# A change to a kernel

A Trainium2 kernel in raw Bass. Each change is traced through the code before it is run; then its result is given, and at the end why.

## The inputs

From the reference program:

~~~python
kernel_name = 'mk_xattn_seq_d4_seqx_r4_3f62eb'
~~~

The reference program's inputs, by name, type and shape:

~~~text
x: float32 [8, 512, 256]
ctx_768: float32 [8, 64, 192]
L0_xattn_Wq1: float32 [256, 1024]
L0_xattn_Wk1: float32 [256, 1024]
L0_xattn_Wv1: float32 [256, 1024]
L0_xattn_Wo1: float32 [1024, 256]
L0_xattn_bo1: float32 [256]
L0_xattn_Wq2: float32 [256, 1024]
L0_xattn_Wk2: float32 [192, 1024]
L0_xattn_Wv2: float32 [192, 1024]
L0_xattn_Wo2: float32 [1024, 256]
L0_xattn_bo2: float32 [256]
L0_xattn_Wp: float32 [256, 2048]
L0_xattn_bp: float32 [2048]
L0_xattn_W2: float32 [1024, 256]
L0_xattn_b2: float32 [256]
L0_xattn_g1: float32 [256]
L0_xattn_be1: float32 [256]
L0_xattn_g2: float32 [256]
L0_xattn_be2: float32 [256]
L0_xattn_g3: float32 [256]
L0_xattn_be3: float32 [256]
L1_xattn_pre_w1: float32 [192, 256]
L1_xattn_pre_w2: float32 [256, 256]
L1_xattn_norm_w: float32 [4, 256]
L1_xattn_in_proj_w: float32 [4, 1024, 256]
L1_xattn_conv_w: float32 [4, 512, 4]
L1_xattn_conv_b: float32 [4, 512]
L1_xattn_x_proj_w: float32 [4, 48, 512]
L1_xattn_dt_proj_w: float32 [4, 512, 16]
L1_xattn_dt_proj_b: float32 [4, 512]
L1_xattn_A_log: float32 [4, 512, 16]
L1_xattn_D_param: float32 [4, 512]
L1_xattn_out_proj_w: float32 [4, 256, 512]
L1_xattn_final_norm_w: float32 [256]
L2_xattn_ln1_w: float32 [256]
L2_xattn_ln1_b: float32 [256]
L2_xattn_ln2_w: float32 [192]
L2_xattn_ln2_b: float32 [192]
L2_xattn_ln3_w: float32 [256]
L2_xattn_ln3_b: float32 [256]
L2_xattn_Wq: float32 [256, 256]
L2_xattn_Wkv: float32 [192, 512]
L2_xattn_Wproj: float32 [256, 256]
L2_xattn_bproj: float32 [256]
L2_xattn_W1: float32 [256, 1024]
L2_xattn_b1: float32 [1024]
L2_xattn_W2: float32 [1024, 256]
L2_xattn_b2: float32 [256]
L3_xattn_Wq: float32 [256, 256]
L3_xattn_bq: float32 [256]
L3_xattn_Wk: float32 [256, 192]
L3_xattn_bk: float32 [256]
L3_xattn_Wv: float32 [256, 192]
L3_xattn_bv: float32 [256]
L3_xattn_Wd: float32 [256, 256]
L3_xattn_bd: float32 [256]
L3_xattn_g_q: float32 [256]
L3_xattn_be_q: float32 [256]
L3_xattn_g_kv: float32 [192]
L3_xattn_be_kv: float32 [192]
~~~

## The kernel

This version passes the check below. Parts that the changes do not touch are left out, as marked.

~~~python
from contextlib import ExitStack
import concourse.bass as bass
from concourse import mybir
F32 = mybir.dt.float32
ALU = mybir.AluOpType
ACT = mybir.ActivationFunctionType
AX = mybir.AxisListType
P = 128
B, T, D, DC = 8, 512, 256, 192
PRE, S1 = 64, 576
KD = D // P
M = 64
# ... lines 13 to 18 stand in the diff
CROWS = (P, DC - P)
VEC_SIZES = [
    ("bo1", 2), ("bo2", 2), ("bp", 16), ("b2_0", 2), ("g1", 2), ("be1", 2), ("g2", 2), ("be2", 2), ("g3", 2), ("be3", 2),
    ("final", 2),
    ("l1w", 2), ("l1b", 2), ("l2w", 2), ("l2b", 2), ("l3w", 2), ("l3b", 2), ("bproj", 2), ("b1", 8), ("b2_2", 2),
    ("bq", 2), ("bk", 2), ("bv", 2), ("bd", 2), ("gq", 2), ("beq", 2), ("gkv", 2), ("bekv", 2),
# ... lines 25 to 31 left out
class Count:
    def __init__(self, n=0):
        self.before, self.n = 0, n
    def __call__(self, ahead=0):
        return self.before + (self.n + ahead)
    def add(self, k=1):
        self.n += k
    def round(self, i, share, start=0):
        self.before, self.n = i * share + start, 0
class Core:
    def __init__(self, nc, ctx, dram):
        self.nc, self.ctx, self.dram = nc, ctx, dram
        sb = lambda name, shape: ctx.enter_context(nc.sbuf_tensor(name, shape, F32))
        self.X = sb("X", [P, KD, B, S1])
        self.C = sb("C", [P, 2, B * M])
        self.vec = sb("vec", [P, NVEC])
        self.ident = sb("ident", [P, P])
        self.mean_d = sb("mean_d", [P, P])
        self.mean_c = sb("mean_c", [P, P])
        self.weights = [sb("weights0", [P, 8192]), sb("weights1", [P, 8192])]
        self.work = sb("work", [P, 25728])
        self.banks = ctx.enter_context(nc.psum_tensor("banks", [P, 8, 512], F32))
        self.lane_v, self.lane_s = self.banks[:, 6, :], self.banks[:, 7, :]
# ... lines 55 to 61 stand in the diff
    def sem(self, name):
        return self.ctx.enter_context(self.nc.semaphore(name))
    def v(self, name, j=0, n=1):
        at = VEC[name][0] + j
        return self.vec[:, at:at + n]
# ... lines 67 to 75 left out
def wview(core, side, at, rows, n):
    return core.weights[side][:, at:at + rows * n].rearrange("p (k n) -> p k n", k=rows)
class Lanes:
    def __init__(self, core, stage):
        self.v_full, self.v_free = core.sem(f"{stage}_v_full"), core.sem(f"{stage}_v_free")
        self.s_full, self.s_free = core.sem(f"{stage}_s_full"), core.sem(f"{stage}_s_free")
class Norm:
    def __init__(self, core, stage):
        self.squared = core.sem(f"{stage}_squared")
        self.rstd = core.sem(f"{stage}_rstd")
        self.scaled = core.sem(f"{stage}_scaled")
        self.ready = core.sem(f"{stage}_normed")
def load_weights(e, core, side, parts):
    for at, src in parts:
        rows, cols = src.shape
        full = rows // P
# ... lines 92 to 100 left out
def norm_mean_pe(e, core, ln, V, x, mean, N):
    e.wait_ge(ln.v_free, V())
    for k, (r, ap) in enumerate(x):
        mm = e.matmul(core.lane_v[:, 0:N], mean[0:r, :], ap, start=(k == 0), stop=(k == len(x) - 1))
    mm.then_inc(ln.v_full, 1)
    V.add()
def norm_variance_pe(e, core, nm, ln, S, n, x, mean, squared, N):
    e.wait_ge(ln.s_free, S())
    e.wait_ge(nm.squared, n + 1)
    for k, (r, _) in enumerate(x):
        mm = e.matmul(core.lane_s[:, 0:N], mean[0:r, :], squared[0:r, k, :], start=(k == 0), stop=(k == len(x) - 1))
    mm.then_inc(ln.s_full, 1)
    S.add()
def norm_centre_dve(e, core, ln, V, x, centred, N):
    e.wait_ge(ln.v_full, V(1))
    for k, (r, ap) in enumerate(x):
        last = e.tensor_tensor(centred[0:r, k, :], ap, core.lane_v[0:r, 0:N], ALU.subtract)
    last.then_inc(ln.v_free, 1)
    V.add()
def norm_scale_dve(e, core, nm, ln, s_done, rows, centred, std, out, g):
    e.wait_ge(ln.s_free, s_done)
    for k, r in enumerate(rows):
        last = e.scalar_tensor_tensor(out=out[0:r, k, :], in0=centred[0:r, k, :], scalar=core.v(g, k)[0:r, :],
                                      in1=std[0:r, :], op0=ALU.mult, op1=ALU.mult)
    last.then_inc(nm.scaled, 1)
def norm_square_act(e, nm, ln, v_done, rows, centred, squared):
    e.wait_ge(ln.v_free, v_done)
    for k, r in enumerate(rows):
        last = e.activation(squared[0:r, k, :], centred[0:r, k, :], ACT.Square)
    last.then_inc(nm.squared, 1)
def norm_root_act(e, core, nm, ln, S, n, std, N):
    lane = core.lane_s[:, 0:N]
    e.wait_ge(ln.s_full, S(1))
    e.activation(lane, lane, ACT.Ln, bias=core.eps[:]).then_inc(nm.rstd, 1)
    e.wait_ge(nm.rstd, n + 1)
    e.activation(std, lane, ACT.Exp, scale=-0.5).then_inc(ln.s_free, 1)
    S.add()
def norm_bias_act(e, core, nm, n, rows, out, be):
    e.wait_ge(nm.scaled, n + 1)
    for k, r in enumerate(rows):
        last = e.activation(out[0:r, k, :], out[0:r, k, :], ACT.Identity, bias=core.v(be, k)[0:r, :])
    last.then_inc(nm.ready, 1)
def norm_pe(e, core, nm, ln, V, S, n, x, mean, squared, N):
    norm_mean_pe(e, core, ln, V, x, mean, N)
    norm_variance_pe(e, core, nm, ln, S, n, x, mean, squared, N)
def norm_dve(e, core, nm, ln, V, S, n, x, centred, std, out, g, N):
    norm_centre_dve(e, core, ln, V, x, centred, N)
    S.add()
    norm_scale_dve(e, core, nm, ln, S(), [r for r, _ in x], centred, std, out, g)
def norm_act(e, core, nm, ln, V, S, n, rows, centred, squared, std, out, be, N):
    V.add()
    norm_square_act(e, nm, ln, V(), rows, centred, squared)
    norm_root_act(e, core, nm, ln, S, n, std, N)
    norm_bias_act(e, core, nm, n, rows, out, be)
def batches(e, body):
    with e.Fori(0, B - 1) as b:
        body(b, True)
    body(B - 1, False)
# ... lines 159 to 165 left out
PAIRS = H0 // 2
def self_attention(core):
    at = 0
    normed, at = core.area(at, KD, T)
    centred, at = core.area(at, KD, T)
    squared, at = core.area(at, KD, T)
    std, at = core.area(at, T)
    q, at = core.area(at, 8, T)
    k_, at = core.area(at, 8, T)
    v_, at = core.area(at, 4, INNER)
    probs, at = core.area(at, 4, 2, T)
    probsT, at = core.area(at, 2, 4, T)
    nmax, at = core.area(at, 4, 2)
    sums, at = core.area(at, 4, 2)
    rsum, at = core.area(at, 4, 2)
    wq, wk, wv, wo = (wview(core, 0, 2048 * j, 2 if j < 3 else 8, INNER if j < 3 else D) for j in range(4))
    ln, nm = Lanes(core, "self"), Norm(core, "self")
    s_full = core.sem("self_scores")
    nmax_ready = core.sem("self_nmax")
    exp_done = core.sem("self_exp")
    rsum_ready = core.sem("self_rsum")
    p_ready = core.sem("self_probs")
    t_full = core.sem("self_t_full")
    tv_free, ts_free = core.sem("self_tv_free"), core.sem("self_ts_free")
    x_in = lambda b: [(P, core.X[:, k, b, PRE:S1]) for k in range(KD)]
    rows = [P] * KD
    MEAN_HEAD, VARIANCE_HEAD = 4, 8
    V_SHARE, S_SHARE = 12 + PAIRS // 2 + 1 + 2, 12 + PAIRS // 2 + 1
    v_done = lambda b: b * V_SHARE + (1 + 12 + MEAN_HEAD // 4 + 1)
    s_done = lambda b: b * S_SHARE + (1 + 12 + VARIANCE_HEAD // 4 + 1)
    with core.nc.Block() as block:
        @block.sync
        def _(e):
            d = core.dram
            load_weights(e, core, 1, [(0, d["L0_xattn_Wq2"]), (2048, d["L0_xattn_Wk2"]), (4096, d["L0_xattn_Wv2"]),
                                      (6144, d["L0_xattn_Wo2"])])
# ... lines 202 to 390 left out
        def _(e):
            with e.Fori(0, B) as b:
                for n in range(H0 * UNITS):
                    slot = n % (2 * UNITS)
                    e.wait_ge(rsum_ready, b * (H0 * UNITS) + (n + 1))
                    e.tensor_tensor(probs[:, slot], probs[:, slot], rsum[:, slot, :].unsqueeze(2).to_broadcast([P, 2, T]), ALU.mult) \
                        .then_inc(p_ready, 1)
def lanes_of(core, ln, V, S):
    return ((core.lane_v, ln.v_free, ln.v_full, V), (core.lane_s, ln.s_free, ln.s_full, S))
def norm_context(core, nth, g, be, out, squared, std):
    ln, nm = core.context_lanes, core.context_norm
# ... lines 402 to 406 left out
        def _(e):
            norm_pe(e, core, nm, ln, *counts(), nth, x, core.mean_c, squared, N)
        @block.vector
        def _(e):
            norm_dve(e, core, nm, ln, *counts(), nth, x, out, std, out, g, N)
        @block.scalar
        def _(e):
            e.preload_act_table_set("natural_log_exp_and_others")
            norm_act(e, core, nm, ln, *counts(), nth, CROWS, out, squared, std, out, be, N)
def cross_attention(core, name, side, weights, heads, width, norm, bias, ctx_norm, prefetch):
# ... lines 417 to 419 left out
    QT = T // P
    at = 0
    normed, at = core.area(at, KD, T)
    centred, at = core.area(at, KD, T)
    squared, at = core.area(at, KD, T)
    std, at = core.area(at, T)
    q, at = core.area(at, tiles, T)
    mixed, at = core.area(at, tiles, T)
    probs, at = core.area(at, QT, heads * M)
    probsT, at = core.area(at, chunks, T)
    kblk, at = core.area(at, tiles, hpt * M)
    vblk, at = core.area(at, chunks, P)
    kmask, at = core.area(at, hpt, M)
    vmask, at = core.area(at, per_tile, P)
    ctx2, at = core.area(at, 2, 2, M)
    rowmax, at = core.area(at, QT, heads)
    rowsum, at = core.area(at, QT, heads)
    if ctx_norm:
        context, at = core.area(at, 2, B * M)
        norm_context(core, 0, ctx_norm[0], ctx_norm[1], context, squared, std)
    else:
        context = core.C
    wq, wk, wv, wo = (wview(core, side, c, r, n) for c, r, n in weights)
    ln, nm = Lanes(core, name), Norm(core, name)
    masks_ready, vmask_ready = core.sem(f"{name}_kmask"), core.sem(f"{name}_vmask")
    ctx_ready = core.sem(f"{name}_ctx_ready")
    s_full = core.sem(f"{name}_scores")
    max_done, shifted = core.sem(f"{name}_max"), core.sem(f"{name}_shifted")
    exp_done = core.sem(f"{name}_exp")
    sum_done, rsum_ready = core.sem(f"{name}_sum"), core.sem(f"{name}_rsum")
    p_ready = core.sem(f"{name}_probs")
    t_full = core.sem(f"{name}_t_full")
    tv_free, ts_free = core.sem(f"{name}_tv_free"), core.sem(f"{name}_ts_free")
    V_GROUPS = inner // 512 if inner > 512 else 1
    v_cols = inner // V_GROUPS
    V_SHARE, S_SHARE = 1 + 1 + V_GROUPS + tiles + 2, 1 + tiles
    BEFORE = 1 + 1 + V_GROUPS
    v_start = lambda b: b * V_SHARE + (BEFORE - KD) if not isinstance(b, int) or b > 0 else BEFORE
    v_done = lambda b: v_start(b) + (tiles // 2 + 1)
    s_done = lambda b: b * S_SHARE + (1 + tiles // 2 + 1)
    v_round = lambda V, b: V.round(b, V_SHARE, BEFORE - KD) if not isinstance(b, int) or b > 0 else V.round(0, V_SHARE, BEFORE)
    rows = [P] * KD
    T_BANK = (4, 0, 2, 4)
    banks = core.banks
    out_bank = lambda m: ((core.lane_v, banks[:, 0, :]), (core.lane_s, banks[:, 1, :]))[m % 2][m // 2 % 2]
    k_bank, v_bank = banks[:, 2, :], (banks[:, 3, :], banks[:, 4, :])
    x_in = lambda b: [(P, core.X[:, k, b, PRE:S1]) for k in range(KD)]
    with core.nc.Block() as block:
        @block.sync
        def _(e):
            prefetch(e)
# ... lines 471 to 479 left out
            def bring_context(b):
                for j in range(2):
                    for k, r in enumerate(CROWS):
                        own = context[0:r, k, bass.ts(b, M)]
                        last = e.tensor_tensor(ctx2[0:r, k, j, :], own, core.one[0:r, 0:1].to_broadcast([r, M]), ALU.mult)
                last.then_inc(ctx_ready, 1)
# ... lines 486 to 607 left out
            def residual(b, m):
                e.wait_ge(ln.v_full, V(1))
                x = core.X[:, m, b, PRE:S1]
                e.scalar_tensor_tensor(out=x, in0=core.lane_v, scalar=core.v(bias, m), in1=x, op0=ALU.add, op1=ALU.add) \
                    .then_inc(ln.v_free, 1)
                V.add()
# ... lines 614 to 688 left out
def feed_forward(core, name, side, w1, w2, norm, b1, b2, gated, prefetch):
    at = 0
    normed, at = core.area(at, KD, T)
    centred, at = core.area(at, KD, T)
    squared, at = core.area(at, KD, T)
    std, at = core.area(at, T)
    hidden, at = core.area(at, 8, T)
    gate, at = core.area(at, 2, T)
    ln, nm = Lanes(core, name), Norm(core, name)
    gelu_done = core.sem(f"{name}_gelu")
    V_SHARE, S_SHARE = (1 + 8 + 2, 1 + 8) if gated else (1 + 4 + 2, 1 + 4)
    x_in = lambda b: [(P, core.X[:, k, b, PRE:S1]) for k in range(KD)]
    if gated:
        groups = [g for m in range(8) for g in ((1, 8 + m), (0, m))]
    else:
        groups = [(m % 2, m) for m in range(8)]
    nth = lambda i: sum(which == groups[i][0] for which, _ in groups[:i])
    bank = lambda i: core.banks[:, 2 * groups[i][0] + nth(i) % 2, :]
    MEAN_AT, VARIANCE_AT = len(groups) // 4, len(groups) // 2
    before = lambda lane, i: sum(which == lane for which, _ in groups[:i])
    v_done = lambda b: b * V_SHARE + (1 + before(0, MEAN_AT) + 1)
    s_done = lambda b: b * S_SHARE + (1 + before(1, VARIANCE_AT) + 1)
    rows = [P] * KD
    with core.nc.Block() as block:
        @block.sync
        def _(e):
            prefetch(e)
        @block.tensor
        def _(e):
# ... lines 718 to 720 left out
            def body(b, more):
                V.round(b, V_SHARE, 1)
                S.round(b, S_SHARE, 1)
                lanes = lanes_of(core, ln, V, S)
                e.wait_ge(nm.ready, b + 1)
                for i, (which, m) in enumerate(groups):
# ... lines 727 to 730 left out
                    _, free, full, c = lanes[which]
# ... lines 732 to 748 left out
        def _(e):
            V, S = Count(), Count()
            norm_dve(e, core, nm, ln, V, S, 0, x_in(0), centred, std, normed, norm[0], T)
            def body(b, more):
# ... lines 753 to 770 left out
                if more:
                    e.wait_ge(ln.s_full, S())
# ... lines 773 to 781 left out
        def _(e):
# ... lines 783 to 785 left out
            def body(b, more):
                V.round(b, V_SHARE, 1)
                S.round(b, S_SHARE, 1)
                for i, (which, m) in enumerate(groups):
# ... lines 790 to 796 left out
                    if which == 1:
                        e.wait_ge(ln.s_full, S(1))
# ... lines 799 to 804 left out
                        e.activation(to, bank(i), ACT.Gelu, bias=core.v(b1, m)).then_inc(ln.s_free, 1)
# ... lines 806 to 814 left out
def feed_forward_0(core):
    d = core.dram
    feed_forward(core, "ff0", 0, wview(core, 0, 0, 2, 2048), wview(core, 0, 4096, 8, D), ("g3", "be3"), "bp", "b2_0", True,
                 lambda e: load_mamba(e, core, 0))
def cross_attention_2(core):
    cross_attention(core, "cross2", 0, [(0, 2, D), (512, 2, D), (1024, 2, D), (1536, 2, D)], 16, 16,
                    ("l1w", "l1b"), "bproj", ("l2w", "l2b"), lambda e: load_last(e, core))
def feed_forward_2(core):
    feed_forward(core, "ff2", 0, wview(core, 0, 2048, 2, HID), wview(core, 0, 4096, 8, D), ("l3w", "l3b"), "b1", "b2_2", False,
                 lambda e: None)
def load_second(e, core):
    d = core.dram
    kv = d["L2_xattn_Wkv"]
    load_weights(e, core, 0, [(0, d["L2_xattn_Wq"]), (512, kv[:, 0:D]), (1024, kv[:, D:2 * D]), (1536, d["L2_xattn_Wproj"]),
                              (2048, d["L2_xattn_W1"]), (4096, d["L2_xattn_W2"])])
def load_last(e, core):
    d = core.dram
# ... lines 832 to 1010 stand in the diff
BODIES = 2 * CHUNKS
UN = 64
PAIRS_N = UN // 2
GROUPS = DI // 64
SP_ = DS // 2
BY_POOL = ((0, 3, 5), (0, 2, 4, 6), (0, 2, 4, 6), (0, 2, 4))
NQ = sum(len(a) for a in BY_POOL)
# ... lines 1018 to 1023 left out
LW = {"norm": (0, 2), "conv_b": (2, 4), "dt_b": (6, 4), "D": (10, 4), "A_log": (14, 64)}
# ... lines 1025 to 1038 left out
def load_first(e, core, layer):
    rows = layer_of(core.dram["conv_rows"], layer)
    e.dma_start(conv_part(core, TAPS - 1), tiled(core.dram["in_w"], layer)[:, :, 0:DI]).then_inc(core.first_loaded, 16)
    for j in range(TAPS - 1):
        e.dma_start(conv_part(core, j)[:, 0, :], rows[j, :].partition_broadcast(P)).then_inc(core.first_loaded, 16)
    e.dma_start(core.weights[1][:, ROW_AT:ROW_AT + DI], rows[TAPS - 1, :].partition_broadcast(P)).then_inc(core.first_loaded, 16)
# ... lines 1045 to 1051 left out
def load_out(e, core, layer):
    e.dma_start(part(core, OUT_AT, KI, D), tiled(core.dram["out_w"], layer)).then_inc(core.out_loaded, 16)
FIRST_LOAD, Z_LOAD, MIDDLE_LOAD, OUT_LOAD = 96, 16, 48, 16
def load_mamba(e, core, _):
    core.first_loaded, core.middle_loaded = core.sem("first_loaded"), core.sem("middle_loaded")
    core.out_loaded, core.z_loaded = core.sem("out_loaded"), core.sem("z_loaded")
# ... lines 1058 to 1061 left out
def prepend(core):
    w1, w2 = wview(core, 0, 6144, 2, D), wview(core, 0, 6656, 2, D)
    hidden, _ = core.area(0, KD, B * M)
    ln = Lanes(core, "pre")
    with core.nc.Block() as block:
        @block.sync
        def _(e):
            load_weights(e, core, 0, [(6144, core.dram["L1_xattn_pre_w1"]), (6656, core.dram["L1_xattn_pre_w2"])])
        @block.tensor
        def _(e):
            e.wait_ge(core.w_loaded[0], core.w_count[0])
            for m in range(KD):
                e.wait_ge(ln.s_free, m)
# ... lines 1075 to 1084 left out
        def _(e):
            for m in range(KD):
                e.wait_ge(ln.s_full, m + 1)
                e.activation(hidden[:, m, :], core.lane_s, ACT.Silu).then_inc(ln.s_free, 1)
        @block.vector
        def _(e):
            for m in range(KD):
                e.wait_ge(ln.v_full, m + 1)
                e.tensor_copy(core.X[:, m, :, 0:PRE], core.lane_v.rearrange("p (b t) -> p b t", b=B)).then_inc(ln.v_free, 1)
# ... lines 1094 to 1096 left out
def table(*names):
    return {name: i for i, name in enumerate(names)}
# ... lines 1099 to 1111 left out
def mamba(core):
    at = 0
    ring, at = core.area(at, RING, 2, TC)
    dt_rep, at = core.area(at, 2, 2, TC)
    u_rep, at = core.area(at, 2, 2, TC)
    x, at = core.area(at, 2, KI, TC)
    z, at = core.area(at, 2, KI, TC)
    dt, at = core.area(at, KI, TC)
    u, at = core.area(at, KI, TC)
    normed, at = core.area(at, 2, KD, TC + TAPS - 1)
    xdbl, at = core.area(at, TC)
    state, at = core.area(at, UN)
    decay, at = core.area(at, UN)
    decay_next, at = core.area(at, UN)
    fold, at = core.area(at, 64)
    zero, at = core.area(at, 1)
    log_1, at = core.area(at, 1)
    far, at = core.area(at, 2)
    tiny, at = core.area(at, 1)
    scrap, at = core.area(at, 24)
# ... lines 1132 to 1138 left out
    banks = core.banks
    ybank = [banks[:, 4, :], banks[:, 5, :]]
    lane_v, lane_s = core.lane_v, core.lane_s
    lanes = (lane_v, lane_s)
    X = core.X.rearrange("p k b t -> p k (b t)")
    chunk = lambda c: X[:, :, (c % CHUNKS) * TC:(c % CHUNKS + 1) * TC]
    scratch = core.nc.dram_tensor("mamba_bc", (2, 2, DS, TC), F32, kind="Internal").ap()
    ln = Lanes(core, "mamba")
    S = lambda name: core.sem(f"mamba_{name}")
# ... lines 1148 to 1150 left out
    squared_ready, rstd, silu = S("squared"), S("rstd"), S("silu")
    bc_stored = S("bc_stored")
    bc_ready = [S(f"bc_ready{a}") for a in range(SP_ // 2)]
    u_done, kept, saved, magnitude, soft = S("u_done"), S("kept"), S("saved"), S("magnitude"), S("soft")
# ... lines 1155 to 1168 left out
    soft_at = lambda N, t, d: val(N, 3 * KI, 3 * KI + 3 * t + d)
# ... lines 1170 to 1296 left out
        ts, tv = ((0, 1), (3, 2))[pair]
# ... lines 1298 to 1306 left out
        at = slice(2 * pair, 2 * pair + 2)
# ... lines 1308 to 1319 left out
        M, (j, t) = (N, in_group[g - 2]) if g >= 2 else (previous(N), in_group[STEP_GROUPS + g - 2])
# ... lines 1321 to 1421 left out
    def residual(e, N, m, c):
        xc = chunk(c + CHUNKS - 1)[:, m, :]
        if m == 0:
            e.wait_ge(ln.s_full, s_at(N, "B0"))
            e.tensor_tensor(xc, xc, lane_s, ALU.add).then_inc(ln.s_free, 1)
        else:
            e.wait_ge(y_full, y_at(N, "B1"))
            e.tensor_tensor(xc, xc, ybank[1], ALU.add).then_inc(y_added, 1)
    def times_c(e, N, n, j, h):
        i = 2 * j + h
        last = e.tensor_tensor(ring_pair(n, j)[:, h, :], banks[:, slot_of(i), :], bc[:, j % SP_, 1, :], ALU.mult)
# ... lines 1433 to 1440 left out
        at = slice(2 * pair, 2 * pair + 2)
# ... lines 1442 to 1730 left out
def final_norm(core):
    squared, _ = core.area(0, 2, KD, T)
    full, logged, rooted = core.sem("final_full"), core.sem("final_logged"), core.sem("final_rooted")
    squared_ready, scaled = core.sem("final_squared"), core.sem("final_scaled")
    lane = lambda b: (core.lane_v, core.lane_s)[b % 2]
    x_in = lambda b: core.X[:, :, b, PRE:S1]
    with core.nc.Block() as block:
        @block.sync
        def _(e):
            load_second(e, core)
        @block.tensor
        def _(e):
            for b in range(B):
                e.wait_ge(squared_ready, b + 1)
                if b >= 2:
                    e.wait_ge(scaled, b - 1)
                for k in range(KD):
                    mm = e.matmul(lane(b), core.mean_d[:], squared[:, b % 2, k, :], start=(k == 0), stop=(k == KD - 1))
                mm.then_inc(full, 1)
        @block.scalar
        def _(e):
            e.preload_act_table_set("natural_log_exp_and_others")
            for b in range(2):
                e.activation(squared[:, b], x_in(b), ACT.Square).then_inc(squared_ready, 1)
            for b in range(B):
                e.wait_ge(full, b + 1)
                e.activation(lane(b), lane(b), ACT.Ln, bias=core.eps[:]).then_inc(logged, 1)
                if b + 2 < B:
                    e.activation(squared[:, b % 2], x_in(b + 2), ACT.Square).then_inc(squared_ready, 1)
                e.wait_ge(logged, b + 1)
                e.activation(lane(b), lane(b), ACT.Exp, scale=-0.5).then_inc(rooted, 1)
        @block.vector
        def _(e):
            for b in range(B):
                e.wait_ge(rooted, b + 1)
                for k in range(KD):
                    x = core.X[:, k, b, PRE:S1]
# ... lines 1768 to 1774 stand in the diff
    with core.nc.Block() as block:
        @block.sync
        def _(e):
            e.dma_start(core.vec[:], d["vec"]).then_inc(core.loaded, 16)
            for k in range(KD):
                e.dma_start(core.X[:, k, :, PRE:S1], d["xT"][k * P:(k + 1) * P]).then_inc(core.loaded, 16)
            load_weights(e, core, 0, [(0, d["L0_xattn_Wq1"]), (2048, d["L0_xattn_Wk1"]), (4096, d["L0_xattn_Wv1"]),
                                      (6144, d["L0_xattn_Wo1"])])
            e.dma_start(core.C[:, 0, :], d["ctxT"][0:P]).then_inc(core.loaded, 16)
            e.dma_start(core.C[0:DC - P, 1, :], d["ctxT"][P:DC]).then_inc(core.loaded, 16)
        @block.gpsimd
        def _(e):
            e.memset(core.mean_d[:], 1.0 / D).then_inc(c_ready, 1)
            e.memset(core.mean_c[:], 1.0 / DC).then_inc(c_ready, 1)
            e.memset(core.eps[:], EPS).then_inc(c_ready, 1)
            e.memset(core.ident[:], 0.0).then_inc(c_ready, 1)
            e.memset(core.one[:], 1.0).then_inc(c_ready, 1)
# ... lines 1792 to 1814 stand in the diff
    def tall(a):
        return np.concatenate([np.asarray(a), np.zeros(2 * P - DC, np.float32)]).reshape(2, P).T
    g = lambda n: np.asarray(i[n])
    def per_layer(a):
        return a.reshape(LAYERS, -1, P, a.shape[-1]).transpose(0, 2, 1, 3).reshape(LAYERS, P, -1)
    layer_parts = {
        "norm": per_layer(g("L1_xattn_norm_w")[..., None]), "conv_b": per_layer(g("L1_xattn_conv_b")[..., None]),
        "dt_b": per_layer(g("L1_xattn_dt_proj_b")[..., None]),
        "D": per_layer(g("L1_xattn_D_param")[..., None]), "A_log": g("L1_xattn_A_log").reshape(LAYERS, GROUPS, 64, SP_, 2).transpose(0, 4, 2, 1, 3).reshape(LAYERS, P, -1),
    }
    parts = {
# ... lines 1826 to 1832 left out
        "b2_2": cols(g("L2_xattn_b2")), "bq": cols(g("L3_xattn_bq")), "bk": cols(g("L3_xattn_bk")),
        "bv": cols(g("L3_xattn_bv")), "bd": cols(g("L3_xattn_bd")), "gq": cols(g("L3_xattn_g_q")),
        "beq": cols(g("L3_xattn_be_q")), "gkv": tall(g("L3_xattn_g_kv")), "bekv": tall(g("L3_xattn_be_kv")),
    }
    a = {
        "xT": g("x").transpose(2, 0, 1), "ctxT": g("ctx_768").transpose(2, 0, 1).reshape(DC, B * M),
        "layer_vec": np.concatenate([layer_parts[n] for n in LW], axis=2),
        "vec": np.concatenate([parts[n] for n, _ in VEC_SIZES], axis=1),
# ... lines 1841 to 1847 stand in the diff
        a[n] = g(n)
    return {n: np.ascontiguousarray(x) for n, x in a.items()}
def kernel(**inputs):
    import concourse.bacc as bacc
    from concourse.bass_utils import run_bass_kernel_spmd
    nc = bacc.Bacc("TRN2", target_bir_lowering=False, num_devices=1)
    arrays = layouts(inputs)
    dram = {n: nc.dram_tensor(f"in_{n}", a.shape, F32, kind="ExternalInput").ap() for n, a in arrays.items()}
    out = nc.dram_tensor("out_T", (D, B, T), F32, kind="ExternalOutput").ap()
# ... lines 1857 to 1859 left out
~~~

## The check

Each version is built for the chip and then run in the instruction-level simulator with its race detector on. The run must end, and the outputs must be finite and agree with the reference within bounds. A version can fail by a data race, a semaphore race, a deadlock, NaN or inf, wrong values, a read of memory that it has not written, or a refusal by the build. The simulator fills memory that was never written with NaN and refuses most reads of bytes that still belong to an earlier tile.

## Change 1, to the kernel above

~~~diff
--- before.py
+++ after.py
@@ -13,6 +13,7 @@
 H0, DH0 = 16, 64
 INNER = H0 * DH0
 HID = 4 * D
+QT = T // P
 LAYERS, DI, DS, DTR, TAPS = 4, 512, 16, 16, 4
 KI = DI // P
 EPS = 1e-5
@@ -55,7 +56,7 @@
         self.eps = sb("eps", [P, 1])
         self.one = sb("one", [P, KI])
         self.const_ready = self.sem("const_ready")
-        self.loaded = self.sem("loaded")
+        self.loaded = self.stored = self.sem("loaded")
         self.w_loaded = [self.sem("w0_loaded"), self.sem("w1_loaded")]
         self.context_lanes, self.context_norm = Lanes(self, "context"), Norm(self, "context")
         self.w_count = [0, 0]
@@ -832,179 +833,272 @@
     load_weights(e, core, 1, [(0, d["L3_Wq"]), (512, d["L3_Wk"]), (1024, d["L3_Wv"]), (1536, d["L3_Wd"])])
 def last_attention(core):
     at = 0
-    normed, at = core.area(at, KD, T)
-    centred, at = core.area(at, KD, T)
-    squared, at = core.area(at, KD, T)
-    std, at = core.area(at, T)
+    centred, at = core.area(at, 4, KD, T)
+    squared, at = core.area(at, 4, KD, T)
+    square_sum, at = core.area(at, 4, T)
     context, at = core.area(at, 2, B * M)
-    q, at = core.area(at, KD, T)
-    kT, at = core.area(at, KD, M)
-    v_, at = core.area(at, D)
-    ctx1, at = core.area(at, 2, M)
-    probs, at = core.area(at, 4, M)
+    ctx_squared, at = core.area(at, 2, B * M)
+    std, at = core.area(at, B * M)
+    kT, at = core.area(at, KD, B * M)
+    vT, at = core.area(at, KD, B * M)
+    kq, at = core.area(at, KD, B * M)
+    kqg, at = core.area(at, KD, B * M)
+    beq_rep, at = core.area(at, KD, P)
+    bq_rep, at = core.area(at, KD, P)
+    offset, at = core.area(at, B // 2, 2 * M)
+    vo, at = core.area(at, B // 2, D)
+    bias, at = core.area(at, KD)
+    rstd, at = core.area(at, 2, 8)
+    probs, at = core.area(at, 2, QT, 2 * M)
     probsT, at = core.area(at, T)
-    mixed, at = core.area(at, KD, T)
-    rowmax, at = core.area(at, 4)
-    rowsum, at = core.area(at, 4)
-    name = "last"
-    norm_context(core, 1, "gkv", "bekv", context, squared, std)
+    rowmax, at = core.area(at, 8)
+    rowsum, at = core.area(at, 8)
     wq, wk, wv, wd = (wview(core, 1, 512 * j, 2, D) for j in range(4))
-    ln, nm = Lanes(core, name), Norm(core, name)
-    ctx_ready = core.sem(f"{name}_ctx_ready")
-    s_full = core.sem(f"{name}_scores")
-    max_done, shifted = core.sem(f"{name}_max"), core.sem(f"{name}_shifted")
-    exp_done = core.sem(f"{name}_exp")
-    sum_done, rsum_ready, p_ready = core.sem(f"{name}_sum"), core.sem(f"{name}_rsum"), core.sem(f"{name}_probs")
-    t_full, t_free = core.sem(f"{name}_t_full"), core.sem(f"{name}_t_free")
-    V_SHARE, S_SHARE = 1 + 2 + 1 + 1 + 2, 1 + 1 + 1
-    x_in = lambda b: [(P, core.X[:, k, b, PRE:S1]) for k in range(KD)]
-    QT = T // P
-    rows = [P] * KD
-    V_BEFORE, S_BEFORE = 3, 1
-    v_done = lambda b: b * V_SHARE + (V_BEFORE + 2)
-    s_done = lambda b: b * S_SHARE + (S_BEFORE + 2)
+    banks = core.banks
+    sem = lambda name: core.sem(f"last_{name}")
+    made, made_dve, made_act = sem("made"), sem("made_dve"), sem("made_act")
+    mean_full, centred_ready, squared_ready, sum_ready = sem("mean_full"), sem("centred"), sem("squared"), sem("square_sum")
+    var_full, logged, rooted = sem("var_full"), sem("logged"), sem("rooted")
+    s_full, soft, exp_done = sem("scores"), sem("soft"), sem("exp")
+    t_full, t_copied, o_full, added = sem("t_full"), sem("t_copied"), sem("o_full"), sem("added")
+    MADE = table("mean", "var", "k0", "k1", "v0", "v1", "q0", "q1", "o0", "o1", "bias", "offset")
+    DVE = table("centred", "scaled", "k0", "v0", "q0", "q1", "o0", "bias", "offset")
+    ACT_ = table("squared", "logged", "std", "normed", "k1", "v1", "q0", "q1", "o1")
+    SOFT = table("scaled", "raised", "max", "shifted", "sum", "rsum", "probs")
+    soft_at = lambda p, name: p * len(SOFT) + SOFT[name] + 1
+    rows = list(enumerate(CROWS))
+    pairs = B // 2
+    o_bank = lambda p, i: banks[:, (4, 5, 3, p % 2)[i], :]
     with core.nc.Block() as block:
+        @block.sync
+        def _(e):
+            for p in range(pairs):
+                e.wait_ge(added, 4 * p + 4)
+                for k in range(KD):
+                    e.dma_start(core.out[k * P:(k + 1) * P, 2 * p:2 * p + 2, :], core.X[:, k, 2 * p:2 * p + 2, PRE:S1]) \
+                        .then_inc(core.stored, 16)
+            e.wait_ge(core.stored, STORED + 16 * KD * pairs)
         @block.gpsimd
         def _(e):
-            def bring_context(b):
-                for k, r in enumerate(CROWS):
-                    own = context[0:r, k, bass.ts(b, M)]
-                    last = e.tensor_tensor(ctx1[0:r, k, :], own, core.one[0:r, 0:1].to_broadcast([r, M]), ALU.mult)
-                last.then_inc(ctx_ready, 1)
-            bring_context(0)
-            with e.Fori(0, B - 1) as b:
-                e.wait_ge(ln.v_free, b * V_SHARE + V_BEFORE)
-                bring_context(b + 1)
+            for b in range(B):
+                e.wait_ge(squared_ready, b + 1)
+                e.tensor_tensor(square_sum[:, b % 4, :], squared[:, b % 4, 0, :], squared[:, b % 4, 1, :], ALU.add).then_inc(sum_ready, 1)
         @block.tensor
         def _(e):
-            V, S = Count(), Count()
+            def means(p):
+                for i in range(2):
+                    b = 2 * p + i
+                    if p > 0:
+                        e.wait_ge(centred_ready, b - 1)
+                    for k in range(KD):
+                        mm = e.matmul(banks[:, 6 + i, :], core.mean_d[:], core.X[:, k, b, PRE:S1], start=(k == 0), stop=(k == KD - 1))
+                    mm.then_inc(mean_full, 1)
+            def scores(p):
+                if p >= 2:
+                    e.wait_ge(added, 4 * (p - 1))
+                for i in range(2):
+                    b = 2 * p + i
+                    e.wait_ge(centred_ready, b + 1)
+                    for t in range(QT):
+                        c = (2 * t + i) * M
+                        for k in range(KD):
+                            mm = e.matmul(banks[:, p % 2, c:c + M], centred[:, b % 4, k, t * P:(t + 1) * P],
+                                          kqg[:, k, b * M:(b + 1) * M], start=(k == 0), stop=(k == KD - 1))
+                    mm.then_inc(s_full, 1)
+                for i in range(2):
+                    b = 2 * p + i
+                    e.wait_ge(sum_ready, b + 1)
+                    for t in range(QT):
+                        c = 8 * (p % 2) + 2 * t + i
+                        mm = e.matmul(banks[:, 2, c:c + 1], square_sum[:, b % 4, t * P:(t + 1) * P], core.mean_d[:, 0:1],
+                                      start=True, stop=True)
+                mm.then_inc(var_full, 1)
+            def turn(p):
+                e.wait_ge(soft, soft_at(p, "probs"))
+                if p > 0:
+                    e.wait_ge(added, 4 * p)
+                for t in range(QT):
+                    mm = e.transpose(banks[:, 3, t * P:(t + 1) * P], probs[:, p % 2, t, :], core.ident[:])
+                mm.then_inc(t_full, 1)
+            def mix(p):
+                e.wait_ge(t_copied, p + 1)
+                for i in range(4):
+                    f, r = i // 2, M * (i % 2)
+                    e.matmul(o_bank(p, i), vo[r:r + M, p, f * P:(f + 1) * P], probsT[r:r + M, :], start=True, stop=True).then_inc(o_full, 1)
             e.wait_ge(core.w_loaded[1], core.w_count[1])
-            norm_pe(e, core, nm, ln, V, S, 0, x_in(0), core.mean_d, squared, T)
-            def project_context(b):
-                e.wait_ge(ctx_ready, b + 1)
-                e.wait_ge(ln.v_free, V())
+            for k, r in rows:
+                mm = e.matmul(banks[:, 0, :], core.mean_c[0:r, :], core.C[0:r, k, :], start=(k == 0), stop=(k == 1))
+            mm.then_inc(made, 1)
+            means(0)
+            e.wait_ge(made_act, ACT_["squared"] + 1)
+            for k, r in rows:
+                mm = e.matmul(banks[:, 1, :], core.mean_c[0:r, :], ctx_squared[0:r, k, :], start=(k == 0), stop=(k == 1))
+            mm.then_inc(made, 1)
+            e.wait_ge(made_act, ACT_["normed"] + 1)
+            for at, w in ((2, wk), (4, wv)):
                 for m in range(KD):
-                    for k, r in enumerate(CROWS):
-                        mm = e.matmul(core.lane_v[:, m * M:(m + 1) * M], wk[0:r, k, m * P:(m + 1) * P], ctx1[0:r, k, :],
-                                      start=(k == 0), stop=(k == 1))
-                mm.then_inc(ln.v_full, 1)
-                V.add()
-                e.wait_ge(ln.v_free, V())
-                for k, r in enumerate(CROWS):
-                    mm = e.matmul(core.lane_v[0:M, 0:D], ctx1[0:r, k, :], wv[0:r, k, :], start=(k == 0), stop=(k == 1))
-                mm.then_inc(ln.v_full, 1)
-                V.add()
-            project_context(0)
-            def body(b, more):
-                V.round(b, V_SHARE, V_BEFORE)
-                S.round(b, S_SHARE, S_BEFORE)
-                lanes = lanes_of(core, ln, V, S)
-                e.wait_ge(nm.ready, b + 1)
-                for m in range(KD):
-                    lane, free, full, c = lanes[m % 2]
-                    e.wait_ge(free, c())
-                    for k in range(KD):
-                        mm = e.matmul(lane, wq[:, k, m * P:(m + 1) * P], normed[:, k, :], start=(k == 0), stop=(k == KD - 1))
-                    mm.then_inc(full, 1)
-                    c.add()
-                e.wait_ge(ln.v_free, V())
-                e.wait_ge(ln.s_free, S())
-                for t in range(QT):
-                    for k in range(KD):
-                        mm = e.matmul(core.banks[:, 0, t * M:(t + 1) * M], q[:, k, t * P:(t + 1) * P], kT[:, k, :],
-                                      start=(k == 0), stop=(k == KD - 1))
-                mm.then_inc(s_full, 1)
-                if more:
-                    norm_mean_pe(e, core, ln, V, x_in(b + 1), core.mean_d, T)
-                    norm_variance_pe(e, core, nm, ln, S, b + 1, x_in(b + 1), core.mean_d, squared, T)
-                e.wait_ge(p_ready, b + 1)
-                for t in range(QT):
-                    mm = e.matmul(core.banks[0:M, 4, t * P:(t + 1) * P], probs[:, t, :], core.ident[:], start=True, stop=True)
-                mm.then_inc(t_full, 1)
-                e.wait_ge(t_free, b + 1)
-                for m in range(KD):
-                    lane, free, full, c = lanes[m % 2]
-                    e.wait_ge(free, c())
-                    e.matmul(lane, v_[0:M, m * P:(m + 1) * P], probsT[0:M, :], start=True, stop=True).then_inc(full, 1)
-                    c.add()
-                if more:
-                    project_context(b + 1)
-                e.wait_ge(ln.v_free, V())
-                e.wait_ge(ln.s_free, S())
-                for m in range(KD):
-                    for k in range(KD):
-                        mm = e.matmul((core.lane_v, core.banks[:, 0, :])[m], wd[:, k, m * P:(m + 1) * P], mixed[:, k, :], start=(k == 0), stop=(k == KD - 1))
-                    mm.then_inc(ln.v_full, 1)
-                    V.add()
-            batches(e, body)
+                    for k, r in rows:
+                        mm = e.matmul(banks[:, at + m, :], w[0:r, k, m * P:(m + 1) * P], context[0:r, k, :], start=(k == 0), stop=(k == 1))
+                    mm.then_inc(made, 1)
+            e.wait_ge(made_dve, DVE["k0"] + 1)
+            e.wait_ge(made_act, ACT_["k1"] + 1)
+            for m in range(KD):
+                for k in range(KD):
+                    mm = e.matmul(banks[:, m, :], wq[:, k, m * P:(m + 1) * P], kT[:, k, :], start=(k == 0), stop=(k == KD - 1))
+                mm.then_inc(made, 1)
+            e.wait_ge(made_dve, DVE["v0"] + 1)
+            e.wait_ge(made_act, ACT_["v1"] + 1)
+            for p in range(pairs):
+                for k in range(KD):
+                    mm = e.matmul(banks[:, 2 + p // 2, p % 2 * D:(p % 2 + 1) * D], vT[:, k, p * P:(p + 1) * P], wd[:, k, :],
+                                  start=(k == 0), stop=(k == KD - 1))
+                if p % 2 == 1:
+                    mm.then_inc(made, 1)
+            for m in range(KD):
+                for k in range(KD):
+                    mm = e.matmul(banks[:, 4, m:m + 1], wd[:, k, m * P:(m + 1) * P], core.v("bv", k), start=(k == 0), stop=(k == KD - 1))
+            mm.then_inc(made, 1)
+            e.wait_ge(made_act, ACT_["q1"] + 1)
+            for k in range(KD):
+                e.matmul(banks[:, 5, :], beq_rep[:, k, :], kq[:, k, :], start=(k == 0), stop=False)
+            for k in range(KD):
+                mm = e.matmul(banks[:, 5, :], bq_rep[:, k, :], kT[:, k, :], start=False, stop=(k == KD - 1))
+            mm.then_inc(made, 1)
+            e.wait_ge(made_dve, DVE["o0"] + 1)
+            e.wait_ge(made_act, ACT_["o1"] + 1)
+            scores(0)
+            for p in range(pairs):
+                if p + 1 < pairs:
+                    means(p + 1)
+                    scores(p + 1)
+                turn(p)
+                mix(p)
         @block.vector
         def _(e):
-            V, S = Count(), Count()
-            norm_dve(e, core, nm, ln, V, S, 0, x_in(0), centred, std, normed, "gq", T)
-            def copy_context():
-                e.wait_ge(ln.v_full, V(1))
-                for m in range(KD):
-                    last = e.tensor_scalar(kT[:, m, :], core.lane_v[:, m * M:(m + 1) * M], core.v("bk", m), None, ALU.add)
-                last.then_inc(ln.v_free, 1)
-                V.add()
-                e.wait_ge(ln.v_full, V(1))
-                e.tensor_copy(v_[0:M, :], core.lane_v[0:M, 0:D]).then_inc(ln.v_free, 1)
-                V.add()
-            copy_context()
-            def body(b, more):
-                V.round(b, V_SHARE, V_BEFORE)
-                e.wait_ge(ln.v_full, V(1))
-                e.tensor_scalar(q[:, 0, :], core.lane_v, core.v("bq", 0), None, ALU.add).then_inc(ln.v_free, 1)
-                V.add()
-                scores = core.banks[:, 0, 0:QT * M].rearrange("p (t m) -> p t m", t=QT)
-                e.wait_ge(s_full, b + 1)
-                e.tensor_reduce(rowmax, scores, AX.X, ALU.max).then_inc(max_done, 1)
-                e.wait_ge(max_done, b + 1)
-                e.tensor_tensor(probs, scores, rowmax.unsqueeze(2).to_broadcast([P, QT, M]), ALU.subtract).then_inc(shifted, 1)
-                if more:
-                    norm_centre_dve(e, core, ln, V, x_in(b + 1), centred, T)
-                e.wait_ge(exp_done, b + 1)
-                e.tensor_reduce(rowsum, probs, AX.X, ALU.add).then_inc(sum_done, 1)
-                e.wait_ge(sum_done, b + 1)
-                e.reciprocal(rowsum, rowsum).then_inc(rsum_ready, 1)
-                e.wait_ge(rsum_ready, b + 1)
-                e.tensor_tensor(probs, probs, rowsum.unsqueeze(2).to_broadcast([P, QT, M]), ALU.mult).then_inc(p_ready, 1)
-                e.wait_ge(t_full, b + 1)
-                e.tensor_copy(probsT[0:M, :], core.banks[0:M, 4, :]).then_inc(t_free, 1)
-                e.wait_ge(ln.v_full, V(1))
-                e.tensor_scalar(mixed[:, 0, :], core.lane_v, core.v("bv", 0), None, ALU.add).then_inc(ln.v_free, 1)
-                V.add()
-                if more:
-                    copy_context()
-                    norm_scale_dve(e, core, nm, ln, s_done(b), rows, centred, std, normed, "gq")
-                for m in range(KD):
-                    e.wait_ge(ln.v_full, V(1))
-                    x = core.X[:, m, b, PRE:S1]
-                    e.scalar_tensor_tensor(out=x, in0=(core.lane_v, core.banks[:, 0, :])[m], scalar=core.v("bd", m), in1=x,
-                                           op0=ALU.add, op1=ALU.add).then_inc(ln.v_free, 1)
-                    V.add()
-            batches(e, body)
+            def centre(b):
+                e.wait_ge(mean_full, b + 1)
+                if b >= 4:
+                    e.wait_ge(s_full, b - 3)
+                e.tensor_tensor(centred[:, b % 4], core.X[:, :, b, PRE:S1], banks[:, 6 + b % 2, :].unsqueeze(1).to_broadcast([P, KD, T]),
+                                ALU.subtract).then_inc(centred_ready, 1)
+            def shift(p):
+                groups = lambda a: a.rearrange("p (g m) -> p g m", m=M)
+                spread = lambda a: a.unsqueeze(2).to_broadcast([P, 8, M])
+                own = probs[:, p % 2].rearrange("p t n -> p (t n)")
+                e.wait_ge(s_full, 2 * p + 2)
+                e.wait_ge(rooted, p + 1)
+                if p >= 2:
+                    e.wait_ge(t_full, p - 1)
+                e.tensor_tensor(groups(own), groups(banks[:, p % 2, :]), spread(rstd[:, p % 2, :]), ALU.mult).then_inc(soft, 1)
+                if p == 0:
+                    e.wait_ge(made_dve, DVE["offset"] + 1)
+                e.wait_ge(soft, soft_at(p, "scaled"))
+                e.tensor_tensor(probs[:, p % 2], probs[:, p % 2], offset[:, p, :].unsqueeze(1).to_broadcast([P, QT, 2 * M]), ALU.add) \
+                    .then_inc(soft, 1)
+                e.wait_ge(soft, soft_at(p, "raised"))
+                e.tensor_reduce(rowmax, groups(own), AX.X, ALU.max).then_inc(soft, 1)
+                e.wait_ge(soft, soft_at(p, "max"))
+                e.tensor_tensor(groups(own), groups(own), spread(rowmax), ALU.subtract).then_inc(soft, 1)
+            def normalise(p):
+                own = probs[:, p % 2].rearrange("p t (g m) -> p (t g) m", m=M)
+                e.wait_ge(exp_done, p + 1)
+                e.tensor_reduce(rowsum, own, AX.X, ALU.add).then_inc(soft, 1)
+                e.wait_ge(soft, soft_at(p, "sum"))
+                e.reciprocal(rowsum, rowsum).then_inc(soft, 1)
+                e.wait_ge(soft, soft_at(p, "rsum"))
+                e.tensor_tensor(own, own, rowsum.unsqueeze(2).to_broadcast([P, 8, M]), ALU.mult).then_inc(soft, 1)
+            def residual(p):
+                for i in range(4):
+                    f, b = i // 2, 2 * p + i % 2
+                    x = core.X[:, f, b, PRE:S1]
+                    e.wait_ge(o_full, 4 * p + i + 1)
+                    e.scalar_tensor_tensor(out=x, in0=o_bank(p, i), scalar=bias[:, f:f + 1], in1=x, op0=ALU.add, op1=ALU.add).then_inc(added, 1)
+            for k in range(KD):
+                ones = core.one[:, 0:1].to_broadcast([P, P])
+                e.tensor_scalar(beq_rep[:, k, :], ones, core.v("beq", k), None, ALU.mult)
+                e.tensor_scalar(bq_rep[:, k, :], ones, core.v("bq", k), None, ALU.mult)
+            e.wait_ge(made, MADE["mean"] + 1)
+            for k, r in rows:
+                last = e.tensor_tensor(context[0:r, k, :], core.C[0:r, k, :], banks[0:r, 0, :], ALU.subtract)
+            last.then_inc(made_dve, 1)
+            centre(0)
+            centre(1)
+            e.wait_ge(made_act, ACT_["std"] + 1)
+            e.wait_ge(made_dve, DVE["centred"] + 1)
+            for k, r in rows:
+                last = e.scalar_tensor_tensor(out=context[0:r, k, :], in0=context[0:r, k, :], scalar=core.v("gkv", k)[0:r, :], in1=std[0:r, :],
+                                              op0=ALU.mult, op1=ALU.mult)
+            last.then_inc(made_dve, 1)
+            e.wait_ge(made, MADE["k0"] + 1)
+            e.tensor_scalar(kT[:, 0, :], banks[:, 2, :], core.v("bk", 0), None, ALU.add).then_inc(made_dve, 1)
+            e.wait_ge(made, MADE["v0"] + 1)
+            e.tensor_copy(vT[:, 0, :], banks[:, 4, :]).then_inc(made_dve, 1)
+            for m in range(KD):
+                e.wait_ge(made, MADE["q0"] + m + 1)
+                e.tensor_scalar(kqg[:, m, :], banks[:, m, :], core.v("gq", m), None, ALU.mult).then_inc(made_dve, 1)
+            e.wait_ge(made, MADE["o0"] + 1)
+            e.tensor_copy(vo[:, 0:2, :], banks[:, 2, :].rearrange("p (a n) -> p a n", a=2)).then_inc(made_dve, 1)
+            e.wait_ge(made, MADE["bias"] + 1)
+            e.tensor_tensor(bias, banks[:, 4, 0:KD], core.v("bd", 0, KD), ALU.add).then_inc(made_dve, 1)
+            e.wait_ge(made, MADE["offset"] + 1)
+            e.tensor_copy(offset, banks[:, 5, :].rearrange("p (a n) -> p a n", a=pairs)).then_inc(made_dve, 1)
+            for p in range(pairs):
+                shift(p)
+                if p + 1 < pairs:
+                    centre(2 * p + 2)
+                    centre(2 * p + 3)
+                normalise(p)
+                residual(p)
         @block.scalar
         def _(e):
-            V, S = Count(), Count()
+            def square(b):
+                e.wait_ge(centred_ready, b + 1)
+                if b >= 4:
+                    e.wait_ge(sum_ready, b - 3)
+                e.activation(squared[:, b % 4], centred[:, b % 4], ACT.Square).then_inc(squared_ready, 1)
+            def root(p):
+                lane = banks[:, 2, 8 * (p % 2):8 * (p % 2) + 8]
+                e.wait_ge(var_full, p + 1)
+                e.activation(lane, lane, ACT.Ln, bias=core.eps[:]).then_inc(logged, 1)
+                e.wait_ge(logged, p + 1)
+                e.activation(rstd[:, p % 2, :], lane, ACT.Exp, scale=-0.5).then_inc(rooted, 1)
             e.preload_act_table_set("natural_log_exp_and_others")
-            norm_act(e, core, nm, ln, V, S, 0, rows, centred, squared, std, normed, "beq", T)
-            def body(b, more):
-                S.round(b, S_SHARE, S_BEFORE)
-                e.wait_ge(ln.s_full, S(1))
-                e.activation(q[:, 1, :], core.lane_s, ACT.Identity, bias=core.v("bq", 1)).then_inc(ln.s_free, 1)
-                S.add()
-                e.wait_ge(shifted, b + 1)
-                e.activation(probs, probs, ACT.Exp).then_inc(exp_done, 1)
-                if more:
-                    norm_square_act(e, nm, ln, v_done(b), rows, centred, squared)
-                    norm_root_act(e, core, nm, ln, S, b + 1, std, T)
-                e.wait_ge(ln.s_full, S(1))
-                e.activation(mixed[:, 1, :], core.lane_s, ACT.Identity, bias=core.v("bv", 1)).then_inc(ln.s_free, 1)
-                S.add()
-                if more:
-                    norm_bias_act(e, core, nm, b + 1, rows, normed, "beq")
-            batches(e, body)
+            e.wait_ge(made_dve, DVE["centred"] + 1)
+            for k, r in rows:
+                last = e.activation(ctx_squared[0:r, k, :], context[0:r, k, :], ACT.Square)
+            last.then_inc(made_act, 1)
+            square(0)
+            e.wait_ge(made, MADE["var"] + 1)
+            e.activation(banks[:, 1, :], banks[:, 1, :], ACT.Ln, bias=core.eps[:]).then_inc(made_act, 1)
+            e.wait_ge(made_act, ACT_["logged"] + 1)
+            e.activation(std, banks[:, 1, :], ACT.Exp, scale=-0.5).then_inc(made_act, 1)
+            square(1)
+            e.wait_ge(made_dve, DVE["scaled"] + 1)
+            for k, r in rows:
+                last = e.activation(context[0:r, k, :], context[0:r, k, :], ACT.Identity, bias=core.v("bekv", k)[0:r, :])
+            last.then_inc(made_act, 1)
+            e.wait_ge(made, MADE["k1"] + 1)
+            e.activation(kT[:, 1, :], banks[:, 3, :], ACT.Identity, bias=core.v("bk", 1)).then_inc(made_act, 1)
+            e.wait_ge(made, MADE["v1"] + 1)
+            e.activation(vT[:, 1, :], banks[:, 5, :], ACT.Copy).then_inc(made_act, 1)
+            for m in range(KD):
+                e.wait_ge(made, MADE["q0"] + m + 1)
+                e.activation(kq[:, m, :], banks[:, m, :], ACT.Copy).then_inc(made_act, 1)
+            e.wait_ge(made, MADE["o1"] + 1)
+            e.activation(vo[:, 2:4, :], banks[:, 3, :].rearrange("p (a n) -> p a n", a=2), ACT.Copy).then_inc(made_act, 1)
+            root(0)
+            for p in range(pairs):
+                own = probs[:, p % 2]
+                e.wait_ge(soft, soft_at(p, "shifted"))
+                e.activation(own, own, ACT.Exp).then_inc(exp_done, 1)
+                if p + 1 < pairs:
+                    square(2 * p + 2)
+                    square(2 * p + 3)
+                    root(p + 1)
+                e.wait_ge(t_full, p + 1)
+                if p > 0:
+                    e.wait_ge(o_full, 4 * p)
+                e.activation(probsT, banks[:, 3, :], ACT.Copy).then_inc(t_copied, 1)
 TC = 512
 CHUNKS = B * S1 // TC
 STEPS = LAYERS * CHUNKS
@@ -1768,7 +1862,7 @@
                     last = e.scalar_tensor_tensor(out=x, in0=x, scalar=core.v("final", k), in1=lane(b), op0=ALU.mult, op1=ALU.mult)
                 last.then_inc(scaled, 1)
 CONSTS = 6
-LOADS = 16 * 5
+LOADS = STORED = 16 * 5
 def start(core):
     d = core.dram
     c_ready = core.const_ready
@@ -1792,23 +1886,15 @@
             e.wait_ge(c_ready, 5)
             e.affine_select(out=core.ident[:], in_=core.ident[:], compare_op=ALU.not_equal, fill=1.0, base=0,
                             pattern=[[-1, P]], channel_multiplier=1).then_inc(c_ready, 1)
-def finish(core, out):
-    stored = core.sem("stored")
-    with core.nc.Block() as block:
-        @block.sync
-        def _(e):
-            for k in range(KD):
-                e.dma_start(out[k * P:(k + 1) * P], core.X[:, k, :, PRE:S1]).then_inc(stored, 16)
-            e.wait_ge(stored, 16 * KD)
 STAGES = [self_attention, cross_attention_0, feed_forward_0, prepend, mamba, final_norm, cross_attention_2, feed_forward_2,
           last_attention]
 def build(nc, dram, out):
     with ExitStack() as ctx:
         core = Core(nc, ctx, dram)
+        core.out = out
         start(core)
         for stage in STAGES:
             stage(core)
-        finish(core, out)
 def layouts(i):
     import numpy as np
     cols = lambda a, w=P: np.asarray(a).reshape(-1, w).T
@@ -1841,7 +1927,7 @@
         "conv_rows": g("L1_xattn_conv_w").reshape(LAYERS, DI, TAPS).transpose(0, 2, 1),
         "in_w": g("L1_xattn_in_proj_w").transpose(0, 2, 1), "x_w": g("L1_xattn_x_proj_w").transpose(0, 2, 1),
         "dt_w": g("L1_xattn_dt_proj_w").transpose(0, 2, 1), "out_w": g("L1_xattn_out_proj_w").transpose(0, 2, 1),
-        "L3_Wq": g("L3_xattn_Wq").T, "L3_Wk": g("L3_xattn_Wk").T, "L3_Wv": g("L3_xattn_Wv").T, "L3_Wd": g("L3_xattn_Wd").T,
+        "L3_Wq": g("L3_xattn_Wq"), "L3_Wk": g("L3_xattn_Wk").T, "L3_Wv": g("L3_xattn_Wv").T, "L3_Wd": g("L3_xattn_Wd").T,
     }
     for n in ["L0_xattn_" + w for w in ("Wq1", "Wk1", "Wv1", "Wo1", "Wq2", "Wk2", "Wv2", "Wo2", "Wp", "W2")] + \
             ["L1_xattn_pre_w1", "L1_xattn_pre_w2"] + ["L2_xattn_" + w for w in ("Wq", "Wkv", "Wproj", "W1", "W2")]:
~~~

### Trace

1. The diff, hunk by hunk.
- Module-level `QT = T // P` = 4.
- `self.loaded = self.stored = self.sem("loaded")`: one semaphore under two names.
- `last_attention` is rewritten. The work area is laid out anew. There are 17 `last_*` semaphores and tables MADE, DVE, ACT_ and SOFT. Banks 0-7 are used by hand, and stores are issued per pair of batches.
- `LOADS = STORED = 16 * 5`.
- `finish` is removed and `core.out = out` is set before the stages.
- `L3_Wq` is no longer transposed on the host.

2. Space, in floats. centred 4096, squared 8192, square_sum 10240, context 11264, ctx_squared 12288, std 12800, kT 13824, vT 14848, kq 15872, kqg 16896, the two rep buffers 17408, offset 17920, vo 18944, bias 18946, rstd 18962, probs 19986, probsT 20498, max and sum 20514. `work` holds 25728, so it fits.

3. Shared semaphore. The loads are vec 1, X 2, C 2, which makes 80. The stores add 16·2·4 = 128. The only wait is `STORED + 16 * KD * pairs` = 208, the full total, so partial DMA increments cannot satisfy it early. Waits for 80 belong to earlier blocks.

4. Algebra. Is `Wq` right untransposed? Formerly q = Wq n + bq with lhsT [in, out]. Now `matmul(banks[:, m], wq[...], kT)` contracts over the output features, giving Wqᵀk, which needs [out, in], the raw matrix. With n = gq·c·rstd + beq, the score is rstd·cᵀ(gq·kq) + beq·kq + bq·k. `kqg`, `beq_rep` with `kq`, and `bq_rep` with `kT` match this term by term. The rep matrices hold one value per row, so bank 5 carries the offset on every partition. For values, vo = vᵀ·wd per pair and bias = wd·bv + bd. Softmax rows sum to 1, so this equals the old form.

5. Layout. Score columns `(2 * t + i) * M` form group g = 2t+i. Variance columns `8 * (p % 2) + 2 * t + i` give the same g. The offset slice p·128 covers batches 2p and 2p+1 and is broadcast over t. Transposed probs put i·64+m on partitions, and `vo[r:r + M, p, ...]` with r = 0 or 64 matches. `residual` uses f = i//2, b = 2p+i%2, the same as `mix`.

6. Setup counts. PE increments `made` as mean, var, k0, k1, v0, v1, q0, q1, o0 (after p=1), o1 (after p=3), bias, offset: 12, in table order. DVE: centred, scaled, k0, v0, q0, q1, o0, bias, offset, 9. ACT: squared, logged, std, normed, k1, v1, q0, q1, o1, 9. All agree. The chain mean → centred → squared → var → std → scaled → normed → k0 has no backward wait.

7. Setup banks. Bank 0 is rewritten for q0 after `made_dve` k0, past the centred read. Bank 1 is rewritten after `made_act` k1, past Ln and Exp. Banks 2 and 3 take vo after DVE v0 and ACT v1. Bank 4 takes the bias after v0 and bank 5 the offset after v1. `beq_rep` and `bq_rep` precede DVE "centred" on that strict FIFO queue and PE has waited k0. The accumulation groups in one bank run one after another, so `start` clears no open sum.

8. One shared read. At `made` ≥ MADE["q0"]+m+1 both DVE (`kqg[:, m, :]`) and ACT (`kq[:, m, :]`) read bank m, and neither waits for the other. Are these races? Both are reads and their destinations differ, so no data hazard exists between them. The Trainium skill's PSUM page does warn that two engines reading one bank and quadrant together raise a collision on hardware. Whether the simulator's detector counts two reads is not visible in the printed lines; this stays open as the main risk.

9. Loop p=0. PE runs scores(0) after DVE o0 and ACT o1, writing bank 0 and bank 2 columns 0-7. means(1) waits centred_ready 1 and 2. scores(1) needs centred_ready 3, 4, given by centre(2) and centre(3) after shift(0). shift(0) needs s_full 2 and rooted 1, both available. scores(1) then writes bank 2 columns 8-15. Could that meet root(0)? No: centre(2) follows `wait_ge(rooted, 1)`. ACT root(1) needs var_full 2, which precedes turn(0) on PE, so ACT's later t_full wait is reachable. No cycle appears.

10. Loop p=1. scores(2) writes bank 0, held by `o_bank(0, 3)`, after `added` ≥ 4. turn(1) waits added ≥ 4 before reusing bank 3, which also frees banks 4 and 5. mix(1) writes bank 3 after t_copied 2. centre(4) overwrites slot 0. It waits s_full ≥ 1 for PE; does ACT's square(0) read precede it? shift(1) waited rooted 2, and root(1) follows squares 0-3, which closes it. square_sum slot 0 is rewritten after square(4), which follows var_full 2. `probsT` is rewritten after o_full ≥ 4.

11. Last trip p=3. shift(3) waits t_full ≥ 2 for probs slot 1. scores(3) waits added ≥ 8. soft reaches 28, as 7 per pair: four increments in shift, three in normalise. rstd slot 1 for root(3) is rewritten after shifted(2), past its read by shift(1). The final residual gives added 16, and sync waits 16 before the last stores.

12. Same-engine hazards. Each DVE read after write in `shift` and `normalise` has a `soft` wait. ACT Ln to Exp has `logged` or `made_act`. The setup scale waits DVE "centred". Context row block k=1 is only touched on 64 rows.

13. Operand rules. Each DVE op has at most one PSUM tensor. GpSimd touches only SBUF. PSUM writes are fp32, and matmul widths are 1 to 512. `mix` uses row tiles 0 and 64, but its four outputs go to four different banks (4, 5, 3, p%2), so the warning about different row tiles sharing a bank is met. `ACT.Copy`, Square and Identity are cheap functions present in every table set.

14. X hazards. residual(p) overwrites X of pair p after centre and PE means of that pair: the mean_full waits close PE's reads, and shift's s_full wait, behind PE's centred_ready waits, closes centre's. Stores read only finished batches, while later residuals touch other bytes.

15. Weighing. No missing wait for a write, no miscounted semaphore and no algebra slip was found. The riskiest new access is the double read of banks 0 and 1 in step 8; later writes there are closed by PE's waits on DVE "o0" and ACT "o1". The riskiest write is `centre(b)` over slot b%4, closed by `e.wait_ge(rooted, p + 1)` in shift. The forecast is a pass, with a bank conflict as the likeliest alternative.

Verdict before the run: it passes the check (chance of passing: 77 in 100).

### Result

The version failed with a data race.

~~~text
PsumBankConflict: PSUM bank conflict (core 0): Activation READ(banks) and the earlier DVE READ(banks) both use PSUM bank 0, partitions 0-31, and nothing orders them: the earlier instruction is DVE instruction #6074 and engine Activation is only synchronized with DVE instructions through #6072.
Prior Instruction I-34203 : DVE TensorScalarPtr wait:S[last_made]>=7 out=[dt.float32@work_set+15872:[[25728, 128], [1, 512]]] in=[dt.float32@banks_set:[[4096, 128], [1, 512]], dt.float32@vec_set+68:[[76, 128], [1, 1]]] op0=AluOpType.mult reverse0=False op1=AluOpType.bypass reverse1=False apply_transpose=False is_tensor_scalar_addr=False is_scalar_tensor_tensor=False is_tensor_tensor_scan=False negate_second_output=False  update:S[last_made_dve]++1
Current Instruction I-34345 : ACT Activation wait:S[last_made]>=7 out=[dt.float32@work_set+14848:[[25728, 128], [1, 512]]] in=[dt.float32@banks_set:[[4096, 128], [1, 512]], 0, 1, 0] func=ActivationFunctionType.Copy  update:S[last_made_act]++1
Prior Instruction Traceback:
  File 
~~~

## Trying a fix

Step 8 found this and left it open: `S[last_made]>=7` is `MADE["q0"]+m+1` at m=0, work offset 15872 is `kqg`, and 14848 is `kq`. ACT needs `made_dve` 5 and 6, `DVE["q0"]+m+1`, before its copies of banks 0 and 1.

~~~diff
--- before.py
+++ after.py
@@ -1084,4 +1084,5 @@
             for m in range(KD):
                 e.wait_ge(made, MADE["q0"] + m + 1)
+                e.wait_ge(made_dve, DVE["q0"] + m + 1)
                 e.activation(kq[:, m, :], banks[:, m, :], ACT.Copy).then_inc(made_act, 1)
             e.wait_ge(made, MADE["o1"] + 1)
~~~

ACT now reads bank m only after DVE's `kqg` read has finished, for both values of m. No count or buffer changes. DVE reaches q0 and q1 on `made` 7 and 8 alone, so the new wait closes no cycle. The later banks are ordered by `added`, `t_copied` and `rooted`. The remaining risk is a second fault or wrong values that this early stop hid. Chance of passing: 88 in 100.

The patched version passed the check.

The run confirms that both pairs of reads, on banks 0 and 1, satisfy the check; it was not run on a chip. The patch cures the fault and takes from the two reads of one bank only their freedom to overlap or to run in the other order. The kept `made` wait adds no order. In the forecast, "on `made` 7 and 8 alone" omits DVE's earlier wait on `made_act` for `std` and PE's waits for `squared`, `normed` and `k1`; ACT signals all four before the new wait, so no cycle follows. Its list for the later banks leaves out `centred_ready`, which frees banks 6 and 7, and `soft`, on which `mix(0)` rests for banks 0, 4 and 5.

## Why change 1 failed

The rule that decides the case is in the Trainium skill's PSUM page: two engines on one bank and quadrant at once collide, reads against reads included. A wait on the common producer orders each reader after the write and not the readers with each other. Before the change each bank of the q projection had one reader: DVE took `core.lane_v` and ACT took `core.lane_s`.

On a chip, overlapping reads would do harm: the same page reports `PSUM_COLLISION`, status 1004, and mostly wrong data for colliding ScalarE and VectorE reads.

The trace in hindsight. Step 8 found the pair and wrote "Both are reads and their destinations differ, so no data hazard exists between them" before it cited the page and left the checker's view "open". The assumption was that a race needs a write. The check's wording lists a data race without defining it, but the page cited in that step names reads against reads.

Two identical `e.wait_ge(made, MADE["q0"] + m + 1)` lines on different engines, both followed by a read of `banks[:, m, :]`, settled it before the run. Step 15 called it the "riskiest new access" but set against it only PE's later waits on `o0` and `o1`; those order later PE writes, not the two reads. Step 13 holds on the row tiles, but that concerns TensorE writes. The recount in step 6 holds, and the patched version relies on its DVE order.

To carry over. When a change makes two engines access one PSUM bank and quadrant, check that those accesses are ordered with each other, two reads and disjoint columns included; a shared wait on the producer does not order two readers.
